# A change to a kernel

A Trainium2 kernel in raw Bass. Each change is traced through the code before it is run; then its result is given, and at the end why.

## The inputs

From the reference program:

~~~python
kernel_name = 'mk_gnn_ffn_d2_gnn_r8_2711c7'
~~~

The reference program's inputs, by name, type and shape:

~~~text
x: float32 [12500, 256]
src: int32 [212500]
dst: int32 [212500]
L0_gnn_W: float32 [256, 256]
L0_gnn_att_src: float32 [4, 64]
L0_gnn_att_dst: float32 [4, 64]
L0_gnn_bias: float32 [256]
L0_ffn_Wr: float32 [256, 8]
L0_ffn_br: float32 [8]
L0_ffn_W1: float32 [8, 256, 256]
L0_ffn_b1: float32 [8, 256]
L0_ffn_g1: float32 [8, 256]
L0_ffn_be1: float32 [8, 256]
L0_ffn_m1: float32 [8, 256]
L0_ffn_v1: float32 [8, 256]
L0_ffn_W2: float32 [8, 256, 256]
L0_ffn_b2: float32 [8, 256]
L0_ffn_g2: float32 [8, 256]
L0_ffn_be2: float32 [8, 256]
L0_ffn_m2: float32 [8, 256]
L0_ffn_v2: float32 [8, 256]
L0_ffn_Wo: float32 [8, 256, 256]
L0_ffn_bo: float32 [8, 256]
L1_gnn_W: float32 [256, 256]
L1_gnn_att_src: float32 [8, 32]
L1_gnn_att_dst: float32 [8, 32]
L1_gnn_bias: float32 [256]
L1_gnn_gamma: float32 [256]
L1_gnn_beta: float32 [256]
L1_ffn_W_gat: float32 [256, 16]
L1_ffn_att_src: float32 [4, 4]
L1_ffn_att_dst: float32 [4, 4]
L1_ffn_b_gat: float32 [16]
L1_ffn_ln_gamma: float32 [16]
L1_ffn_ln_beta: float32 [16]
L1_ffn_W1: float32 [4, 256, 512]
L1_ffn_b1: float32 [4, 512]
L1_ffn_W2: float32 [4, 512, 256]
L1_ffn_b2: float32 [4, 256]
L1_ffn_edge_index: int32 [2, 131072]
~~~

## The kernel

This version passes the check below. Parts that the changes do not touch are left out, as marked.

~~~python
from contextlib import ExitStack
import concourse.bass as bass
from concourse import mybir
ALU = mybir.AluOpType
ACT = mybir.ActivationFunctionType
AX = mybir.AxisListType
F32 = mybir.dt.float32
I32 = mybir.dt.int32
P = 128
NODES, DIM = 12500, 256
NB = -(-NODES // P)
CHUNK = 4
# ... lines 13 to 15 left out
KC = DIM // P
# ... lines 17 to 19 left out
KEY = 1 << 29
END = (1 << 30) - (1 << 15)
LOW = -1.0e30
SLOPE = 0.2
FLOOR = -200.0
LN_EPS = 1e-5
BN_EPS = 1e-3
# ... lines 27 to 33 stand in the diff
    def __init__(self, nc, stage):
        self.nc, self.stage, self.stack, self.sems = nc, stage, ExitStack(), []
    def __enter__(self):
        self.stack.__enter__()
        return self
    def __exit__(self, *e):
        if e[0] is None and self.sems:
# ... lines 41 to 44 left out
    def sb(self, name, shape, dt=F32):
        return self.stack.enter_context(self.nc.sbuf_tensor(f"{self.stage}_{name}", list(shape), dt))
    def ps(self, name, shape, dt=F32):
        return self.stack.enter_context(self.nc.psum_tensor(f"{self.stage}_{name}", list(shape), dt))
    def sem(self, name):
        self.sems.append(self.nc.alloc_semaphore(f"{self.stage}_{name}"))
        return self.sems[-1]
class Link:
    def __init__(self, eng, sem, base=0):
        self.eng, self.sem, self.base, self.n = eng, sem, base, 0
# ... lines 55 to 85 left out
def sort_keys(nc, K, name, src, dst, keys, tag, own, tables):
# ... lines 87 to 99 left out
    with Ctx(nc, name) as c:
# ... lines 101 to 116 left out
        with nc.Block() as block:
# ... lines 118 to 131 left out
            def _(dve):
# ... lines 133 to 178 left out
                tables.scale(dve, 0)
                own_moves = 0
                for j in range(1, PB + 1):
# ... lines 182 to 202 left out
                    for k in range(LB - 1, -1, -1):
                        exchange(apart(M, 1 << k))
                        if k == LB // 2 and j < PB:
                            tables.scale(dve, j)
# ... lines 207 to 227 left out
class FirstTables:
    SLOTS, LOT, STORES = 7, 8, 4
    def __init__(self, nc, K, name, xin, ws, table, copies):
# ... lines 231 to 235 left out
        self.done = [p.stop for p in self.pairs]
    def place(self, c):
        L, C = self.LOT, self.ws.shape[2]
        self.x = [c.sb(f"x{s}", [P, 2, DIM]) for s in range(2 * L)]
        self.xn = [c.sb(f"xn{s}", [P, 2, DIM]) for s in range(L)]
        self.xT = [c.sb(f"xT{h}", [P, KC, 2, P]) for h in range(2)]
# ... lines 242 to 249 left out
        (self.counted, self.var_ready, self.sd_ready, self.inverted, self.scaled, self.xn_ready, self.xT_ready,
         self.xT_copied, self.h_ready, self.h_copied) = (c.sem(n) for n in (
             "counted", "var_ready", "sd_ready", "inverted", "scaled", "xn_ready", "xT_ready", "xT_copied", "h_ready",
             "h_copied"))
    def load(self, sp):
        self.copies(sp)
        for n in range(self.N):
            s = n % len(self.x)
            if n >= len(self.x):
                sp.wait_ge(self.xn_ready, n - len(self.x) + 1)
# ... lines 260 to 282 left out
    def scale(self, dve, slot):
        nc, h, w = self.nc, slot % 2, 2 * len(self.pairs[slot])
        if slot >= 2:
            dve.wait_ge(self.xn_ready, self.done[slot - 2])
# ... lines 287 to 292 left out
    def even(self, act):
        nc, ST = self.nc, self.STORES
        def root(slot):
            w, h = 2 * len(self.pairs[slot]), slot % 2
            act.wait_ge(self.var_ready, self.done[slot])
            nc.scalar.activation(self.sd[h][:, 0:w, :], self.mv[h][:, 0:w, 1:2], ACT.Sqrt, bias=self.K["eps"][:, 0:1])\
                .then_inc(self.sd_ready, 1)
        def norm(slot):
            h = slot % 2
            act.wait_ge(self.scaled, slot + 1)
            if slot:
                act.wait_ge(self.xT_ready, self.done[slot - 1])
            for n in self.pairs[slot]:
                for j in range(2):
                    q = (n % self.LOT) * 2 + j
                    m = nc.scalar.activation(self.xn[n % self.LOT][:, j, :], self.x[n % len(self.x)][:, j, :],
                                             ACT.Identity, bias=self.off[h][:, q, :], scale=self.rstd[h][:, q, :])
                m.then_inc(self.xn_ready, 1)
        def copy_xT(n):
# ... lines 312 to 314 left out
            nc.scalar.copy(self.xT[n % 2][:, :, :, :], self.xTp[n % 2][:, :, :, :]).then_inc(self.xT_copied, 1)
# ... lines 316 to 335 left out
    def multiply(self, pe, slot):
        nc, pairs = self.nc, self.pairs[slot]
        def turn(n):
            pe.wait_ge(self.xn_ready, n + 1)
            if n >= 2:
                pe.wait_ge(self.xT_copied, n - 1)
            for k in range(KC):
                for j in range(2):
                    mm = nc.tensor.transpose(self.xTp[n % 2][:, k, j, :], self.xn[n % self.LOT][:, j, k * P:(k + 1) * P],
                                             self.K["ident"][:, :])
            mm.then_inc(self.xT_ready, 1)
        def rows(n):
# ... lines 348 to 350 left out
            for j in range(2):
                for k in range(KC):
                    mm = nc.tensor.matmul(self.hp[j][:, 0:self.ws.shape[2]], self.xT[n % 2][:, k, j, :], self.ws[:, k, :],
# ... lines 354 to 361 left out
class RouterOrder:
# ... lines 363 to 394 left out
    def keep(self, sp):
# ... lines 396 to 403 left out
        sp.dma_start(self.firstc[:, :], self.firsts.partition_broadcast(P)).then_inc(self.firsts_in, 16)
# ... lines 405 to 438 left out
    def vector(self, dve, banks):
        nc, K, keys, M = self.nc, self.K, self.keys, self.M
        tt, ts = nc.vector.tensor_tensor, nc.vector.tensor_scalar
        link = Link(dve, self.made)
# ... lines 443 to 467 left out
        link.n = 2
# ... lines 469 to 536 left out
        def count_below(a, b, width, near):
            less = near if width == SEP else self.less.rearrange("p (b s) -> p b s", s=width)
            link(tt(less, near, target[:, a:b].unsqueeze(2).to_broadcast([P, b - a, width]), ALU.is_lt))
# ... lines 540 to 542 left out
        for piece in range(self.PIECES):
            size = NB // self.PIECES
            count_below(piece * size, (piece + 1) * size, P,
                        self.firstc[:, :].unsqueeze(1).to_broadcast([P, size, P]))
# ... lines 547 to 581 left out
class EdgeSums:
# ... lines 583 to 625 left out
        dst, dstf, inner, before = self.dst, self.dstf, self.lone, self.run
        link = Link(dve, self.ready)
# ... lines 628 to 649 left out
        link(nc.vector.scalar_tensor_tensor(out=tmpn[:, :], in0=self.start[:, :], scalar=-1.0,
                                            in1=self.count[:, :], op0=ALU.add, op1=ALU.add))
# ... lines 652 to 656 left out
    LOTS, AHEAD = 8, 4
# ... lines 658 to 685 left out
    def weigh(self, act, g, n):
        act.wait_ge(self.diff_ready, g + 1)
        self.nc.scalar.activation(self.diff[:, :, 0:n, :], self.diff[:, :, 0:n, :], ACT.Exp).then_inc(self.exp_ready, 1)
# ... lines 689 to 692 left out
        link = Link(dve, self.piece, g * (self.HIGHS + self.SUMS))
# ... lines 694 to 706 left out
        link(nc.vector.scalar_tensor_tensor(out=score, in0=score, scalar=SLOPE, in1=score, op0=ALU.mult, op1=ALU.max))
# ... lines 708 to 720 left out
        link = Link(dve, self.piece, g * (self.HIGHS + self.SUMS) + self.HIGHS)
# ... lines 722 to 824 left out
def edge_layout(nc, K, name, keys, cols, lay, lasts, arena, table, slot, room, landed):
    KB = cols // P
    assert keys.shape[1] == cols and KB % 4 == 0
    with Ctx(nc, name) as c:
# ... lines 829 to 842 left out
        before = c.sb("before", [P, 1])
# ... lines 844 to 858 left out
        here, there, after = nodef[:, 1:cols + 1], nodef[:, 0:cols], nodef[:, 2:cols + 2]
        with nc.Block() as block:
            @block.sync
            def _(sp):
# ... lines 863 to 866 left out
                sp.dma_start(reach, lay["reach"].partition_broadcast(P)).then_inc(reach_in, 16)
# ... lines 868 to 890 left out
            def _(act):
# ... lines 892 to 896 left out
                nc.scalar.activation(ends[:, :, :, :], ends[:, :, :, :], ACT.Copy, scale=LOW).then_inc(scaled, 1)
# ... lines 898 to 996 left out
def sum_messages(nc, K, name, tiles, H, table, lay, sums, room, more, beside, landed, begun=0):
    W, R, D, G, T = DIM + H, DIM + 2 * H, DIM // H, H // 4, SPAN
    N = tiles // T
    LOTS, LEAD, BANKS, RING = T // LOT, 4, 6, 4
    HEAD = T // 2
    STEPS = 19
    WC, AC = slice(DIM, DIM + H), slice(DIM, DIM + 2 * H)
    HELD = LOTS
    assert tiles % T == 0 and N % 2 == 1 and H % 4 == 0 and BANKS == LEAD + 2 and LOTS % RING == 0
    with Ctx(nc, name) as c:
# ... lines 1007 to 1012 left out
        row = lambda u: now[u // LOT % HELD][:, u % LOT, :]
# ... lines 1014 to 1043 left out
        held = [c.sem(f"held{s}") for s in range(HELD)]
        METAS = 1 + P // T + 1
        with nc.Block() as block:
            @block.sync
            def _(sp):
# ... lines 1049 to 1086 left out
                for s in range(HELD):
                    sp.wait_ge(held[s], N * LOTS // HELD * 16)
# ... lines 1089 to 1216 left out
            def _(dve):
# ... lines 1218 to 1221 left out
                def weigh(s, a, k, turn):
                    done = lambda n: dve.wait_ge(weighed, k * STEPS + n)
# ... lines 1224 to 1322 left out
                def message(a, k, u):
# ... lines 1324 to 1326 left out
                    tt(m, m, weight[:, u, :].unsqueeze(2).to_broadcast([P, H, D]), ALU.mult).then_inc(msg_ready, 1)
                def add(a, k, u):
                    before = row((u - 1) % T)
                    dve.wait_ge(added, k * T + u + BANKS)
                    if u == 0:
                        dve.wait_ge(fixed, k + 1)
                        for cs, w in ((slice(0, DIM), D), (WC, 1)):
                            m = stt(out=carried[:, cs].rearrange("p (h d) -> p h d", h=H),
                                    in0=fixp[:, 0:H].unsqueeze(2).to_broadcast([P, H, w]), scalar=1.0,
# ... lines 1336 to 1339 left out
                    if u % LOT == 0:
                        s = u // LOT % HELD
                        if u // LOT < HELD:
                            if k > 0:
                                dve.wait_ge(held[s], k * (LOTS // HELD * 16))
                        else:
                            dve.wait_ge(held[s], k * (LOTS // HELD * 16) + 16 * (u // LOT // HELD))
# ... lines 1347 to 1349 left out
                def early(a, k):
                    for u in range(HEAD):
                        message(a, k, u)
                        if u == 1:
                            weigh(17, a, k, None)
                        if u >= LEAD:
                            add(a, k, u - LEAD)
                def both(o, a, k, turn):
                    for s in range(HEAD):
                        weigh(s, a, k, turn)
                        message(o, k - 1, HEAD + s)
                        add(o, k - 1, HEAD - LEAD + s)
                    for u in range(LEAD):
                        message(a, k, u)
                        if u == 1:
                            weigh(17, a, k, None)
# ... lines 1366 to 1374 left out
                for s in range(HEAD):
                    weigh(s, 0, 0, 0)
# ... lines 1377 to 1386 left out
                for s in range(HEAD):
                    weigh(s, 0, N - 1, N // 2)
# ... lines 1389 to 1416 left out
def begin(nc, c, x, xp, arena, fill, layers):
# ... lines 1418 to 1424 left out
    with Ctx(nc, "begin") as s:
# ... lines 1426 to 1433 left out
        with nc.Block() as block:
            @block.sync
            def _(sp):
                for w, att_src, att_dst, ws, at, F, att, prod in work:
                    sp.dma_start(ws[:, :, at:at + F], w.rearrange("(k p) f -> p k f", p=P)).then_inc(loaded, 16)
                    for q, a in enumerate((att_src, att_dst)):
                        sp.dma_start(att[:, q, :], a.rearrange("h d -> (h d)").partition_broadcast(P))\
                          .then_inc(loaded, 16)
            @block.vector
            def _(dve):
# ... lines 1444 to 1446 left out
                for w, att_src, att_dst, ws, at, F, att, prod in work:
                    H = att_src.shape[0]
                    for q, o in ((0, 0 if at else F), (1, at + F if at else F + H)):
                        link(nc.vector.tensor_tensor(prod, ws[:, :, at:at + F],
                                                     att[:, q, :].unsqueeze(1).to_broadcast([P, KC, F]), ALU.mult))
# ... lines 1452 to 1461 left out
def node_tables(nc, K, name, xin, ws, table, bias):
# ... lines 1463 to 1465 left out
    with Ctx(nc, name) as c:
        x = [c.sb(f"x{s}", [P, 2, DIM]) for s in range(XS)]
        xn = [c.sb(f"xn{h}", [P, 2, DIM]) for h in range(2)]
        xT = [c.sb(f"xT{h}", [P, KC, 2, P]) for h in range(2)]
# ... lines 1470 to 1478 left out
        (var_ready, sd_ready, scaled, off_ready, xn_ready, xT_ready, xT_copied, h_ready, h_copied, counted, more_in,
         blank) = (
            c.sem(n) for n in ("var_ready", "sd_ready", "scaled", "off_ready", "xn_ready", "xT_ready", "xT_copied",
# ... lines 1482 to 1486 left out
        with nc.Block() as block:
            @block.sync
            def _(sp):
                for n in range(N):
                    if n >= XS:
                        sp.wait_ge(xn_ready, n - XS + 1)
                    sp.dma_start(x[n % XS][:, :, :], xv[:, 2 * n:2 * n + 2, :]).then_inc(x_in[n % XS], 16)
                    if n == 0:
                        sp.dma_start(more[:, 0:DIM], bias.partition_broadcast(P)).then_inc(more_in, 16)
            @block.vector
            def _(dve):
# ... lines 1498 to 1511 left out
                def scale(n):
                    h = n % 2
                    dve.wait_ge(sd_ready, n + 1)
                    if n >= 2:
                        dve.wait_ge(xn_ready, n - 1)
# ... lines 1517 to 1531 left out
                for n in range(N + 4):
                    if n < N:
                        spread(n)
                    if 0 <= n - 1 < N:
                        scale(n - 1)
# ... lines 1537 to 1546 left out
            def _(act):
# ... lines 1548 to 1551 left out
                def copy_xT(n):
                    act.wait_ge(xT_ready, n + 1)
                    nc.scalar.copy(xT[n % 2][:, :, :, :], xTp[n % 2][:, :, :, :]).then_inc(xT_copied, 1)
                def norm(n):
# ... lines 1556 to 1558 left out
                    for j in range(2):
                        m = nc.scalar.activation(xn[n % 2][:, j, :], x[n % XS][:, j, :], ACT.Identity,
                                                 bias=off[n % 2][:, j, :], scale=rstd[n % 2][:, j, :])
                    m.then_inc(xn_ready, 1)
# ... lines 1563 to 1570 left out
            def _(pe):
                def turn(n):
                    pe.wait_ge(xn_ready, n + 1)
                    for k in range(KC):
                        for j in range(2):
                            mm = nc.tensor.transpose(xTp[n % 2][:, k, j, :], xn[n % 2][:, j, k * P:(k + 1) * P],
                                                     K["ident"][:, :])
                    mm.then_inc(xT_ready, 1)
                def multiply(n):
# ... lines 1580 to 1582 left out
                    for j in range(2):
                        for k in range(KC):
                            mm = nc.tensor.matmul(hp[n % 2][j][:, 0:C], xT[n % 2][:, k, j, :], ws[:, k, :],
# ... lines 1586 to 1599 left out
def finish_and_route(nc, K, name, acc, H, xin, xout, gamma, ws, table, keep, arena, sums, start, count, fill, starti, turned):
# ... lines 1601 to 1604 left out
    KEPT = HELD * CHUNK // 2
    held = lambda n: acc[:, n % KEPT * 2:n % KEPT * 2 + 2, :]
    with Ctx(nc, name) as c:
# ... lines 1608 to 1617 left out
        xn = [arena[:, at + s * 2 * DIM:at + (s + 1) * 2 * DIM].rearrange("p (j d) -> p j d", j=2) for s in range(2)]
        xT = ring("xT", [P, KC, 2, P])
# ... lines 1620 to 1625 left out
        (par_in, inverted, divided, counted, var_ready, sd_ready, scaled, off_ready, normed, gained, done,
         counted2, var2_ready, sd2_ready, scaled2, off2_ready, xn_ready, xT_ready, xT_copied, h_ready, h_copied,
         kept, placed) = (c.sem(n) for n in (
             "par_in", "inverted", "divided", "counted", "var_ready", "sd_ready", "scaled", "off_ready",
             "normed", "gained", "done", "counted2", "var2_ready", "sd2_ready", "scaled2", "off2_ready", "xn_ready",
# ... lines 1631 to 1637 left out
        gains = par[:, :].unsqueeze(1).to_broadcast([P, 2, DIM])
        with nc.Block() as block:
            @block.sync
            def _(sp):
                def load(n):
                    sp.dma_start(x[n % R][:, :, :], xv[:, 2 * n:2 * n + 2, :]).then_inc(x_in[n % R], 16)
                sp.dma_start(par[:, :], gamma.partition_broadcast(P)).then_inc(par_in, 16)
                for n in range(R):
                    load(n)
                for n in range(R, N + LATE):
                    if n < N:
                        sp.wait_ge(done, n - R + 1)
                        load(n)
                    if 0 <= n - TURNED < N:
                        m = n - TURNED
                        sp.wait_ge(xT_copied, m + 1)
                        sp.dma_start(turned[m], xT[m % R][:, :, :, :].rearrange("p k j t -> p (k j t)"))\
# ... lines 1655 to 1680 left out
            def _(act):
# ... lines 1682 to 1685 left out
                def norm(n):
                    act.wait_ge(off_ready, n + 1)
                    if n >= R:
                        act.wait_ge(done, n - R + 1)
                    for j in range(2):
                        m = nc.scalar.activation(u[n % R][:, j, :], t[n % R][:, j, :], ACT.Identity,
                                                 bias=off[n % R][:, j, :], scale=rstd[n % R][:, j, :])
                    m.then_inc(normed, 1)
                def store(n):
                    act.wait_ge(done, n + 1)
# ... lines 1696 to 1700 left out
                def norm2(n):
# ... lines 1702 to 1704 left out
                    for j in range(2):
                        m = nc.scalar.activation(xn[n % 2][:, j, :], y[n % R][:, j, :], ACT.Identity,
                                                 bias=off2[n % R][:, j, :], scale=rstd2[n % R][:, j, :])
                    m.then_inc(xn_ready, 1)
                def copy_xT(n):
# ... lines 1710 to 1713 left out
                    nc.scalar.copy(xT[n % R][:, :, :, :], xTp[n % 2][:, :, :, :]).then_inc(xT_copied, 1)
# ... lines 1715 to 1724 left out
            def _(pe):
                def turn(n):
                    pe.wait_ge(xn_ready, n + 1)
                    if n >= 2:
                        pe.wait_ge(xT_copied, n - 1)
                    for k in range(KC):
                        for j in range(2):
                            mm = nc.tensor.transpose(xTp[n % 2][:, k, j, :], xn[n % 2][:, j, k * P:(k + 1) * P],
                                                     K["ident"][:, :])
                    mm.then_inc(xT_ready, 1)
                def multiply(n):
# ... lines 1736 to 1738 left out
                    for j in range(2):
                        for k in range(KC):
                            mm = nc.tensor.matmul(hp[n % 2][:, j, :], xT[n % R][:, k, j, :], ws[:, k, :],
# ... lines 1742 to 1749 left out
            def _(dve):
# ... lines 1751 to 1755 left out
                def divide(n):
# ... lines 1757 to 1759 left out
                    tt(heads(t[n % R][:, :, :]), heads(held(n)[:, :, 0:DIM]),
                       rden[:, 2 * n:2 * n + 2, :].unsqueeze(3).to_broadcast([P, 2, H, D]), ALU.mult)\
# ... lines 1762 to 1772 left out
                def scale(n):
# ... lines 1774 to 1782 left out
                def finish(n):
                    dve.wait_ge(x_in[n % R], 16 * (n // R + 1))
                    if n >= R:
                        dve.wait_ge(stored[n % R], 16 * (n // R))
                        dve.wait_ge(xn_ready, n - R + 1)
                    dve.wait_ge(gained, n + 1)
                    tt(y[n % R][:, :, :], u[n % R][:, :, :], x[n % R][:, :, :], ALU.add).then_inc(done, 1)
                def spread2(n):
                    dve.wait_ge(done, n + 1)
# ... lines 1792 to 1813 left out
                for n in range(N + 6):
                    for step, lag in ((divide, 0), (invert, -1), (spread, 1), (scale, 2), (gain, 3), (gather, 1), (offset, 2),
# ... lines 1816 to 1818 left out
def normalise(nc, K, dve, link, x, stats, mv, sd, rstd, xn, var_ready, sd_ready, passed, count, J):
# ... lines 1820 to 1825 left out
    m.then_inc(var_ready, 1)
    dve.wait_ge(sd_ready, count)
    link(nc.vector.reciprocal(rstd[:, 0:J, :], sd[:, 0:J, :]))
    for j in range(J):
        m = nc.vector.tensor_scalar(xn[:, j, :], x[:, j, :], mv[:, j, 0:1], rstd[:, j, :], ALU.subtract, ALU.mult)
    return m
def mixing_weights(nc, c, name, arena, wr, br, w1, b1, bn1, w2, b2, bn2, wo, bo):
# ... lines 1833 to 1843 stand in the diff
            loads.append((w["par"][:, l, q, :], d.rearrange("e (k p) -> p (e k)", p=P)))
    w["loads"] = len(loads)
    def issue(sp):
        with nc.allow_non_contiguous_dma("features of a parameter go to the partitions"):
            for o, d in loads:
                sp.dma_start(o, d).then_inc(w["w_in"], 16)
        for q, d in enumerate((w1, w2, wo)):
            sp.dma_start(big[q].rearrange("p (g h) -> p g h", h=DIM), d.rearrange("e (k p) h -> p (e k) h", p=P))\
# ... lines 1852 to 1858 stand in the diff
    NT = CHUNK * P
    YPC = 2 * NE
    LINKS, XLINKS, AHEAD = 6, 6, 2
    at = lambda i, J: slice(i % HELD * CHUNK, i % HELD * CHUNK + J)
    with Ctx(nc, name) as c:
        scale, shift = c.sb("scale", [P, 2, NE, KC]), c.sb("shift", [P, 2, NE, KC])
        x, xn = (c.sb(n, [P, CHUNK, DIM]) for n in ("x", "xn"))
        par_a, rden = c.sb("bias", [P, DIM]), c.sb("rden", [P, CHUNK, H])
        par_b = c.sb("beta", [P, DIM])
        chunks = w["rest"][:, 0:5 * KC * NT].rearrange("p (q k t) -> p q k t", q=5, k=KC)
        xT, h1s, h2s = chunks[:, 0, :, :], [chunks[:, 1 + j, :, :] for j in range(2)], [chunks[:, 3 + j, :, :] for j in range(2)]
# ... lines 1870 to 1875 stand in the diff
        yp = [c.ps(f"yp{m}", [P, 2, DIM]) for m in range(2)]
        tp = [c.ps(f"tp{m}", [P, CHUNK, P]) for m in range(2)]
        (par_ready, root_ready, x_in, var_ready, sd_ready, xn_ready, xT_ready, xT_copied, logits_ready,
         scores_ready, exp_ready, biased, h1_ready, h1_done, h2_ready, h2_done, y_ready,
         y_used, x_used, ysum_ready, stored, passed, ch, normalised, bias_in, raised,
         lifted_out) = (c.sem(n) for n in (
             "par_ready", "root_ready", "x_in", "var_ready", "sd_ready", "xn_ready", "xT_ready", "xT_copied",
# ... lines 1883 to 1888 stand in the diff
            @block.sync
            def _(sp):
# ... lines 1891 to 1896 stand in the diff
                    sp.dma_start(x[:, 0:J, :], xv[:, bass.ds(i * CHUNK + CHUNK, J), :]).then_inc(x_in, 16)
                for i in range(0, order.chunks):
                    load(i)
                order.keep(sp)
                for i in range(order.chunks, NCH - 2):
                    load(i)
                load(NCH - 2, LAST)
                order.starts(sp)
            @block.gpsimd
            def _(pool):
                def store(i, J=CHUNK):
# ... lines 1908 to 1911 left out
                    nc.gpsimd.tensor_tensor(rows, rows, par_b[:, :].unsqueeze(1).to_broadcast([P, J, DIM]), ALU.add)\
# ... lines 1913 to 1915 left out
                def fetch(i):
                    if i >= HELD:
                        pool.wait_ge(lifted_out, 16 * (i - HELD + 1))
# ... lines 1919 to 1943 left out
            def _(act):
                act.wait_ge(w_in, 16 * w["loads"])
                nc.scalar.activation(scale[:, :, :, :], par[:, :, 4, :, :], ACT.Sqrt, bias=K["bneps"][:, 0:1])\
# ... lines 1947 to 1952 left out
                def copy_xT(i, J=CHUNK):
                    for k in range(KC):
                        act.wait_ge(xT_ready, i * KC + k + 1)
                        nc.scalar.copy(xT[:, k, 0:J * P], tp[k][:, 0:J, :].rearrange("p a b -> p (a b)"))\
                          .then_inc(xT_copied, 1)
                def step(i, J, later):
                    for e in range(NE):
                        for l, (pp, hs, ready, done) in enumerate(((h1p, h1s, h1_ready, h1_done),
                                                                   (h2p, h2s, h2_ready, h2_done))):
                            for m in range(KC):
                                act.wait_ge(ready, i * (NE * KC) + e * KC + m + 1)
                                nc.scalar.activation(hs[e % 2][:, m, 0:J * P], pp[m][:, 0:J * P], ACT.Relu,
                                                     bias=shift[:, l, e, m:m + 1], scale=scale[:, l, e, m:m + 1])\
                                  .then_inc(done, 1)
                            if e == 0 and l == 0:
                                act.wait_ge(scores_ready, i + 1)
                                nc.scalar.activation(wgt[:, 0:J, :], wgt[:, 0:J, :], ACT.Exp).then_inc(exp_ready, 1)
                            if e == NE - 1 and l == 0 and later:
                                copy_xT(i + 1, later)
                        if e == 1 and later:
                            root(i + 1, later)
# ... lines 1974 to 1980 left out
            def _(pe):
                pe.wait_ge(w_in, 16 * w["loads"])
                def turn(i, J=CHUNK):
                    pe.wait_ge(xn_ready, i + 1)
                    for k in range(KC):
                        for j in range(J):
                            mm = nc.tensor.transpose(tp[k][:, j, :], xn[:, j, k * P:(k + 1) * P], K["ident"][:, :])
# ... lines 1988 to 1995 left out
                                                  rhs[:, k, 0:J * P], start=(k == 0), stop=(k == KC - 1))
                        mm.then_inc(ready, 1)
                def open_chunk(i, J):
                    pe.wait_ge(xT_copied, i * KC + KC)
                    arrived(0, i)
                    layer(h1p, w1s, 0, xT, h1_ready, J)
                def step(i, J, later, level=None):
# ... lines 2003 to 2020 stand in the diff
                            open_chunk(i + 1, later)
                        if e == NE - 2 and later:
                            if level is not None:
                                pe.wait_ge(order.emptied, level + 1)
                            turn(i + 1, later)
                        pe.wait_ge(h2_done, i * (NE * KC) + (e + 1) * KC)
                        if e == 0:
# ... lines 2028 to 2036 left out
                        if level is not None and e in (0, 5):
                            order.turn(pe, tp, level * 2 + (1 if e == 0 else 2))
# ... lines 2039 to 2051 left out
            def _(dve):
# ... lines 2053 to 2055 left out
                link(nc.vector.reciprocal(scale[:, :, :, :], scale[:, :, :, :]))
                for l in range(2):
                    link(nc.vector.tensor_tensor(scale[:, l, :, :], scale[:, l, :, :], par[:, l, 1, :, :], ALU.mult))
                    link(nc.vector.tensor_tensor(shift[:, l, :, :], par[:, l, 0, :, :], par[:, l, 3, :, :],
                                                 ALU.subtract))
                    link(nc.vector.tensor_tensor(shift[:, l, :, :], shift[:, l, :, :], scale[:, l, :, :], ALU.mult))
# ... lines 2062 to 2064 left out
                def normal(i, J=CHUNK):
# ... lines 2066 to 2070 left out
                    link(nc.vector.tensor_tensor(heads(rows), heads(rows),
                                                 share.unsqueeze(3).to_broadcast([P, J, H, D]), ALU.mult))
                    dve.wait_ge(bias_in, 32)
                    link(nc.vector.tensor_tensor(rows, rows, par_a[:, :].unsqueeze(1).to_broadcast([P, J, DIM]), ALU.add))
                    dve.wait_ge(x_in, i * 16 + 16)
                    link(nc.vector.tensor_tensor(rows, rows, x[:, 0:J, :], ALU.add))
                    dve.sem_inc(x_used, 1)
# ... lines 2078 to 2091 stand in the diff
                    dve.wait_ge(exp_ready, i + 1)
                    link(nc.vector.tensor_reduce(tot[:, 0:J], w, AX.X, ALU.add))
                    link(nc.vector.reciprocal(tot[:, 0:J], tot[:, 0:J]))
                    link(nc.vector.tensor_tensor(w, w, tot[:, 0:J].unsqueeze(2).to_broadcast([P, J, NE]), ALU.mult))
                    for e in range(NE):
                        dve.wait_ge(y_used, now(e))
                        for j in range(J):
                            row = rows[:, j, :]
                            m = nc.vector.scalar_tensor_tensor(out=row, in0=bos[:, e, :], scalar=wgt[:, j, e:e + 1],
# ... lines 2101 to 2103 left out
                        for q in range(Q):
                            dve.wait_ge(y_ready, i * YPC + Q * e + q + 1)
                            for j in range(2 * q, 2 * q + 2):
                                row = rows[:, j, :]
                                m = nc.vector.scalar_tensor_tensor(out=row, in0=yp[q][:, j % 2, :],
                                                                   scalar=wgt[:, j, e:e + 1], in1=row,
                                                                   op0=ALU.mult, op1=ALU.add)
                            m.then_inc(y_used, 1)
                            if q == 0 and 0 < e < NE - 1 and not looped:
# ... lines 2113 to 2124 stand in the diff
                for i in range(last + 1, last + 3):
                    step(i, CHUNK, CHUNK, True)
                step(last + 3, CHUNK, CHUNK)
                step(last + 4, CHUNK, CHUNK, True)
                step(last + 5, CHUNK, LAST, True)
                step(NCH - 1, LAST, 0)
                assert next(ordering, True)
def expert_weights(nc, c, name, arena, w1, b1, w2, b2):
    NE, _, HID = w1.shape
# ... lines 2134 to 2138 left out
    w = {"w1s": parts[0].rearrange("p (e k h) -> p e k h", e=NE, k=KC),
         "w2s": parts[1].rearrange("p (e k h) -> p e k h", e=NE, k=HC),
         "b2s": parts[2].rearrange("p (e d) -> p e d", e=NE), "b1s": c.sb(f"{name}b1s", [P, NE * HC]),
         "w_in": c.sem(f"{name}w_in"), "rest": arena[:, at:]}
    loads = [(parts[0].rearrange("p (g h) -> p g h", h=HID), w1.rearrange("e (k p) h -> p (e k) h", p=P)),
             (parts[1].rearrange("p (g h) -> p g h", h=DIM), w2.rearrange("e (k p) h -> p (e k) h", p=P)),
             (parts[2], b2.rearrange("e d -> (e d)").partition_broadcast(P)),
             (w["b1s"][:, :], b1.rearrange("e (k p) -> p (e k)", p=P))]
    w["loads"] = len(loads)
    def issue(sp):
        with nc.allow_non_contiguous_dma("features of a bias go to the partitions"):
            for o, d in loads:
                sp.dma_start(o, d).then_inc(w["w_in"], 16)
    return w, issue
def expert_outputs(nc, K, name, turned, z, w, edges, room):
    w1s, w2s, b2s, w_in = w["w1s"], w["w2s"], w["b2s"], w["w_in"]
    NE, HC = w1s.shape[1], w2s.shape[2]
    NT = CHUNK * P
# ... lines 2157 to 2160 left out
    xT = [t.rearrange("p (k t) -> p k t", k=KC) for t in (w["rest"][:, at:at + KC * NT], room[:, 0:KC * NT])]
    HALF_T = NT // 2
    with Ctx(nc, name) as c:
# ... lines 2164 to 2171 left out
        with nc.Block() as block:
            @block.sync
            def _(sp):
                def load(i, J):
                    for q in range(J // 2):
                        sp.dma_start(xT[i % 2][:, :, q * HALF_T:(q + 1) * HALF_T],
# ... lines 2178 to 2181 left out
                def step(i, J, later, g=None):
                    if later:
                        if i > 0:
                            sp.wait_ge(h_ready, i * (NE * HC))
                        load(i + 1, later)
# ... lines 2187 to 2210 left out
            def _(act):
                def step(i, J, g=None):
                    for e in range(NE):
# ... lines 2214 to 2218 left out
                        if e == 2 and g is not None:
                            edges.weigh(act, g, edges.G)
                edges.keep_nodes(act)
                act.wait_ge(w_in, 16 * w["loads"])
# ... lines 2223 to 2228 left out
            def _(pe):
                def arrived(i, J):
                    pe.wait_ge(xT_in[i % 2], 16 * (CHUNK // 2) * (i // 2) + 16 * (J // 2))
                def hidden(i, e, J):
                    for m in range(HC):
                        pe.wait_ge(h_done, i * (NE * HC) + e * HC + m + 1)
                        for k in range(KC):
                            mm = nc.tensor.matmul(hp[m][:, 0:J * P], w1s[:, e, k, m * P:(m + 1) * P], xT[i % 2][:, k, 0:J * P],
                                                  start=(k == 0), stop=(k == KC - 1))
                        mm.then_inc(h_ready, 1)
                def step(i, J, later):
                    Q = J // 2
                    for e in range(NE):
                        if e + 1 < NE:
                            hidden(i, e + 1, J)
                        elif later:
                            arrived(i + 1, later)
                            hidden(i + 1, 0, later)
# ... lines 2247 to 2255 left out
                pe.wait_ge(w_in, 16 * w["loads"])
# ... lines 2257 to 2263 left out
            def _(dve):
# ... lines 2265 to 2267 left out
                dve.wait_ge(w_in, 16 * w["loads"])
                def step(i, J, g=None, pair=None, half=0):
                    Q = J // 2
                    for e in range(NE):
                        dve.wait_ge(z_free, i * NE + e + 1)
                        for q in range(Q):
                            dve.wait_ge(y_ready, i * (2 * NE) + Q * e + q + 1)
                            nc.vector.tensor_tensor(zs[e % 2][:, 2 * q:2 * q + 2, :], yp[q][:, :, :],
                                                    b2s[:, e, :].unsqueeze(1).to_broadcast([P, 2, DIM]), ALU.add)\
# ... lines 2277 to 2293 left out
def choose_and_sum(nc, K, name, rsum, endi, has, H, NE, asn, adn, hn, bias, gamma, beta, xin, z, out, arena):
# ... lines 2295 to 2299 left out
    with Ctx(nc, name) as c:
# ... lines 2301 to 2320 left out
        (par_in, score_ready, own_ready, var_ready, sd_ready, top_ready, exp_ready, ch, gated, spread_ready, begun, summed,
         done) = (
            c.sem(n) for n in ("par_in", "score_ready", "own_ready", "var_ready", "sd_ready", "top_ready",
                               "exp_ready", "ch", "gated", "spread_ready", "begun", "summed", "done"))
# ... lines 2325 to 2329 left out
        with nc.Block() as block:
            @block.sync
            def _(sp):
                for q, a in enumerate((bias, gamma, beta)):
                    sp.dma_start(par[:, q, :], a.partition_broadcast(P)).then_inc(par_in, 16)
# ... lines 2335 to 2349 left out
            def _(pe):
                for n in range(N):
# ... lines 2352 to 2354 left out
                    if n >= YS:
                        pe.wait_ge(done, n - YS + 1)
# ... lines 2357 to 2362 left out
            def _(act):
                def weigh(q, n):
                    act.wait_ge(score_ready, 2 * q + 1)
                    nc.scalar.activation(own[:, 0:n, :], own[:, 0:n, :], ACT.Exp).then_inc(own_ready, 1)
                    act.wait_ge(score_ready, 2 * q + 2)
                    nc.scalar.activation(old[:, 0:n, :], old[:, 0:n, :], ACT.Exp).then_inc(own_ready, 1)
                    act.wait_ge(var_ready, q + 1)
                    nc.scalar.activation(var[:, 0:n, :], var[:, 0:n, :], ACT.Sqrt, bias=K["eps"][:, 0:1], scale=1.0 / F)\
                      .then_inc(sd_ready, 1)
                    act.wait_ge(top_ready, q + 1)
                    nc.scalar.activation(sc[:, 0:n, :], sc[:, 0:n, :], ACT.Exp, scale=1.0 / H).then_inc(exp_ready, 1)
                def store(n):
                    s = n % YS
                    act.wait_ge(done, n + 1)
# ... lines 2377 to 2381 left out
                def widen(part, n):
# ... lines 2383 to 2385 left out
                    for j in range(2):
                        for e in range(1, NE):
                            m = nc.scalar.activation(diag[n % DS][:, j, e - 1, :], K["ident"][:, :], ACT.Identity,
                                                     scale=gate[:, 2 * n + j, e:e + 1])
                    m.then_inc(spread_ready, 1)
                for q, (a, b) in enumerate(PARTS):
                    weigh(q, b - a)
# ... lines 2393 to 2401 left out
            def _(dve):
                link = Link(dve, ch)
                tt, ts, stt = nc.vector.tensor_tensor, nc.vector.tensor_scalar, nc.vector.scalar_tensor_tensor
                def choose(part, a, b):
                    n = b - a
                    wide = lambda t, w: t.to_broadcast([P, n, w])
                    param = lambda q: par[:, q, :].unsqueeze(1).to_broadcast([P, n, F])
                    heads = lambda t: t.rearrange("p b (h e) -> p b h e", h=H)
                    spread = lambda t: t.unsqueeze(3).to_broadcast([P, n, H, NE])
# ... lines 2411 to 2415 left out
                    link(tt(got, got, has[:, a:b].unsqueeze(2).to_broadcast([P, n, X]), ALU.mult))
                    link(tt(high, high, none[:, a:b].unsqueeze(2).to_broadcast([P, n, H]), ALU.add))
# ... lines 2418 to 2446 left out
                    against = lambda t: t.unsqueeze(2).to_broadcast([P, n, NE, NE])
                    of = lambda t: t.unsqueeze(3).to_broadcast([P, n, NE, NE])
# ... lines 2449 to 2451 left out
                    link(tt(level, level, lower[:, :, :].unsqueeze(1).to_broadcast([P, n, NE, NE]), ALU.mult))
# ... lines 2453 to 2464 left out
                def begin(n):
                    s = n % XS
                    dve.wait_ge(x_in[s], 32 * (n // XS + 1))
                    if n >= YS:
                        dve.wait_ge(done, n - YS + 1)
# ... lines 2470 to 2473 left out
                def add(n):
# ... lines 2475 to 2478 left out
                    tt(y[n % YS][:, :, :], part0[n % YS][:, :, :], rest[n % YS][:, :, :], ALU.add).then_inc(done, 1)
# ... lines 2480 to 2492 left out
def gnn_two_layers(nc, a, out):
    def dram(name, shape, dt=F32):
        return nc.dram_tensor(name, shape, dt).ap()
    with Ctx(nc, "k") as c:
# ... lines 2497 to 2499 left out
        H, NE = a["L1_ffn_att_src"].shape
# ... lines 2501 to 2512 left out
        mixing, load_mixing = mixing_weights(
            nc, c, "f0", arena, a[f + "Wr"], a[f + "br"], a[f + "W1"], a[f + "b1"],
            tuple(a[f + n] for n in ("g1", "be1", "m1", "v1")), a[f + "W2"], a[f + "b2"],
            tuple(a[f + n] for n in ("g2", "be2", "m2", "v2")), a[f + "Wo"], a[f + "bo"])
        f = "L1_ffn_"
        experts, load_experts = expert_weights(nc, c, "f1", arena, a[f + "W1"], a[f + "b1"], a[f + "W2"], a[f + "b2"])
# ... lines 2519 to 2536 left out
        with Ctx(nc, "g0") as g:
# ... lines 2538 to 2541 left out
            acc = g.sb("acc", [P, HELD * CHUNK, DIM + heads[0]])
# ... lines 2543 to 2557 left out
        with Ctx(nc, "g1") as g:
            node_tables(nc, K, "g1nt", xs[2], wide[1], htab[1], a["L1_gnn_bias"])
            acc = g.sb("acc", [P, HELD * CHUNK, DIM + heads[1]])
            sum_messages(nc, K, "g1sm", tiles, heads[1], htab[1], lay, sums[1],
                         acc[:, :, :].rearrange("p b w -> p (b w)"), experts["rest"], load_experts,
# ... lines 2563 to 2565 left out
        with Ctx(nc, "r") as r:
# ... lines 2567 to 2572 left out
            with Ctx(nc, "re") as e:
                edges = EdgeSums(nc, K, e, rcols, H, F, table, rsorted, rstart, rcount, nodes, made, fill,
                                 rsum, endi, has)
                expert_outputs(nc, K, "f1", turned, z, experts, edges, room)
# ... lines 2577 to 2601 left out
~~~

## The check

Each version is built for the chip and then run in the instruction-level simulator with its race detector on. The run must end, and the outputs must be finite and agree with the reference within bounds. A version can fail by a data race, a semaphore race, a deadlock, NaN or inf, wrong values, a read of memory that it has not written, or a refusal by the build. The simulator fills memory that was never written with NaN and refuses most reads of bytes that still belong to an earlier tile.

## Change 1, to the kernel above

~~~diff
--- before.py
+++ after.py
@@ -27,7 +27,7 @@
 HALF = 8
 BODY = 2 * HALF
 LOT = 4
-HELD = 21
+HELD = 20
 SPAN = 32
 EARLY = 20
 class Ctx:
@@ -1833,11 +1833,11 @@
     NE = w1.shape[0]
     size = NE * KC * DIM
     big = [arena[:, q * size:(q + 1) * size] for q in range(3)]
-    w = {"wrs": c.sb(f"{name}wrs", [P, KC, NE]), "brs": c.sb(f"{name}brs", [P, NE]), "bos": c.sb(f"{name}bos", [P, NE, DIM]),
+    w = {"wr": wr, "brs": c.sb(f"{name}brs", [P, NE]), "bos": c.sb(f"{name}bos", [P, NE, DIM]),
          "par": c.sb(f"{name}par", [P, 2, 5, NE * KC]), "w_in": c.sem(f"{name}w_in"), "big_in": [c.sem(f"{name}big_in{q}") for q in range(3)],
          "rest": arena[:, 3 * size:],
          "big": [t.rearrange("p (e k h) -> p e k h", e=NE, k=KC) for t in big]}
-    loads = [(w["wrs"][:, :, :], wr.rearrange("(k p) e -> p k e", p=P)), (w["brs"][:, :], br.partition_broadcast(P)),
+    loads = [(w["brs"][:, :], br.partition_broadcast(P)),
              (w["bos"][:, :, :].rearrange("p e d -> p (e d)"), bo.rearrange("e d -> (e d)").partition_broadcast(P))]
     for l, arrays in enumerate(((b1,) + bn1, (b2,) + bn2)):
         for q, d in enumerate(arrays):
@@ -1852,7 +1852,7 @@
               .then_inc(w["big_in"][q], 16)
     return w, issue
 def mix_experts(nc, K, name, acc, H, bias, xin, xout, beta, lifted, w, order, sums):
-    wrs, brs, bos, w_in = w["wrs"], w["brs"], w["bos"], w["w_in"]
+    brs, bos, w_in = w["brs"], w["bos"], w["w_in"]
     w1s, w2s, wos = w["big"]
     NE = brs.shape[1]
     par = w["par"][:, :, :, :].rearrange("p l q (e k) -> p l q e k", k=KC)
@@ -1870,6 +1870,8 @@
         D = DIM // H
         stats, mv = c.sb("stats", [P, CHUNK, 6]), c.sb("mv", [P, CHUNK, 2])
         sd, rstd = c.sb("sd", [P, CHUNK, 1]), c.sb("rstd", [P, CHUNK, 1])
+        wrs = c.sb("wrs", [P, DIM, NE])
+        logits, products = c.sb("logits", [P, CHUNK, NE]), c.sb("products", [P, 2, DIM])
         wgt, top, tot = c.sb("wgt", [P, CHUNK, NE]), c.sb("top", [P, CHUNK]), c.sb("tot", [P, CHUNK])
         h1p = [c.ps(f"h1p{m}", [P, NT]) for m in range(KC)]
         h2p = [c.ps(f"h2p{m}", [P, NT]) for m in range(KC)]
@@ -1883,6 +1885,7 @@
              "logits_ready", "scores_ready", "exp_ready", "biased", "h1_ready", "h1_done",
              "h2_ready", "h2_done", "y_ready", "y_used", "x_used", "ysum_ready", "stored", "passed",
              "ch", "normalised", "bias_in", "raised", "lifted_out"))
+        wr_in = c.sem("wr_in")
         xv = xin.rearrange("(b p) d -> p b d", p=P)
         ov, lv = (t.rearrange("(b p) d -> p b d", p=P) for t in (xout, lifted))
         with nc.Block() as block:
@@ -1891,6 +1894,8 @@
                 sp.dma_start(x[:, :, :], xv[:, 0:CHUNK, :]).then_inc(x_in, 16)
                 sp.dma_start(par_a[:, :], bias.partition_broadcast(P)).then_inc(bias_in, 16)
                 sp.dma_start(par_b[:, :], beta.partition_broadcast(P)).then_inc(bias_in, 16)
+                sp.dma_start(wrs[:, :, :].rearrange("p d e -> p (d e)"), w["wr"].rearrange("d e -> (d e)").partition_broadcast(P))\
+                  .then_inc(wr_in, 16)
                 order.load(sp)
                 def load(i, J=CHUNK):
                     sp.wait_ge(x_used, i + 1)
@@ -2003,18 +2008,11 @@
                     Q = J // 2
                     def free(e, q):
                         pe.wait_ge(y_used, i * YPC + e * Q + q + (1 if Q == 2 or e == 0 else 2))
-                    for j in range(J):
-                        for k in range(KC):
-                            mm = nc.tensor.matmul(tp[0][:, 0, j * NE:(j + 1) * NE], xT[:, k, j * P:(j + 1) * P],
-                                                  wrs[:, k, :], start=(k == 0), stop=(k == KC - 1))
-                    mm.then_inc(logits_ready, 1)
                     for e in range(NE):
                         pe.wait_ge(h1_done, i * (NE * KC) + (e + 1) * KC)
                         if e == 0:
                             arrived(1, i)
                         layer(h2p, w2s, e, h1s[e % 2], h2_ready, J)
-                        if e == 0:
-                            pe.wait_ge(scores_ready, i + 1)
                         if e + 1 < NE:
                             layer(h1p, w1s, e + 1, xT, h1_ready, J)
                         elif later:
@@ -2078,14 +2076,25 @@
                     normalise(nc, K, dve, link, rows, stats, mv, sd, rstd, xn, var_ready, sd_ready, passed, i + 1,
                               J).then_inc(xn_ready, 1)
                     assert link.n == XLINKS
+                def weigh(i, J, experts):
+                    dve.wait_ge(xn_ready, i + 1)
+                    for e in experts:
+                        for j in range(J):
+                            done = i * NE * CHUNK + (e if e > 1 else 1 - e) * J + j
+                            if done >= 2:
+                                dve.wait_ge(logits_ready, done - 1)
+                            nc.vector.tensor_tensor_reduce(out=products[:, done % 2, :], in0=xn[:, j, :], in1=wrs[:, :, e],
+                                                           scale=1.0, scalar=0.0, op0=ALU.mult, op1=ALU.add,
+                                                           accum_out=logits[:, j, e:e + 1])\
+                                .then_inc(logits_ready, 1)
                 def step(i, J, later, looped=False):
                     link = Link(dve, ch, i * LINKS + base)
                     Q = J // 2
                     w, now = wgt[:, 0:J, :], lambda n: i * YPC + n * Q + 2
                     rows = acc[:, at(i, J), 0:DIM]
-                    dve.wait_ge(logits_ready, i + 1)
-                    link(nc.vector.tensor_tensor(w, tp[0][:, 0, 0:J * NE].rearrange("p (j e) -> p j e", e=NE),
-                                                 brs[:, :].unsqueeze(1).to_broadcast([P, J, NE]), ALU.add))
+                    dve.wait_ge(logits_ready, i * NE * CHUNK + NE * J)
+                    link(nc.vector.tensor_tensor(w, logits[:, 0:J, :], brs[:, :].unsqueeze(1).to_broadcast([P, J, NE]),
+                                                 ALU.add))
                     link(nc.vector.tensor_reduce(top[:, 0:J], w, AX.X, ALU.max))
                     link(nc.vector.tensor_tensor(w, w, top[:, 0:J].unsqueeze(2).to_broadcast([P, J, NE]), ALU.subtract))
                     dve.sem_inc(scores_ready, 1)
@@ -2113,12 +2122,16 @@
                                 next(ordering, None)
                         if e == 0 and later:
                             normal(i + 1, later)
+                        elif later:
+                            weigh(i + 1, later, (e, 0) if e == 1 else (e,))
                     dve.wait_ge(y_used, now(NE))
                     dve.sem_inc(ysum_ready, 1)
                     assert link.n == LINKS
                 assert NE == order.SLOTS + 2
                 ordering = order.vector(dve, tp)
                 normal(0)
+                dve.wait_ge(wr_in, 16)
+                weigh(0, CHUNK, (1, 0) + tuple(range(2, NE)))
                 last = order.chunks
                 for i in range(last + 1):
                     step(i, CHUNK, CHUNK)
~~~

### Trace

1. The diff, hunk by hunk.
   - `HELD` goes from 21 to 20. It sizes `acc` (`HELD * CHUNK` blocks) and sets the slots in `at`, `fetch` and `KEPT`.
   - `mixing_weights` drops the `wrs` tile and its load and keeps the DRAM operand as `w["wr"]`.
   - `mix_experts` stops unpacking `wrs`.
   - It adds `wrs [P, DIM, NE]`, `logits [P, CHUNK, NE]` and `products [P, 2, DIM]`.
   - It adds semaphore `wr_in` and a broadcast DMA on sync.
   - PE loses the router matmuls into `tp[0]`, their increment, and the wait on `scores_ready`.
   - DVE gains `weigh`; the first link of `step` reads `logits`; `weigh` is called at e >= 1 and once before the loop.

2. Does `w_in` still reach its count? `w["loads"] = len(loads)` follows the shorter list. ACT and PE wait `16 * w["loads"]`, so the threshold falls with the load. `wrs` moves to `wr_in`: one DMA adds 16, and DVE waits 16 before the first `weigh`. Both counts agree.

3. Is the new layout right? The DMA flattens `wr` as `d e -> (d e)` and gives every partition the whole matrix. The destination is `p (d e)`, DIM*NE elements on both sides. `wrs[:, :, e]` is then column e over d = 0..255, with step NE. `xn[:, j, :]` holds features 0..255 of one node per partition. The old product split d into `(k p)` and contracted `xT`, a copy of the transposed `xn`; it is the same dot product. The accumulator lands in `logits[:, j, e]`, and the bias link reads `[P, J, NE]` against a matching broadcast.

4. Is `tensor_tensor_reduce` legal here? Both inputs are fp32 in SBUF from partition 0, so they start in the same quadrant, which avoids the hang in the Trainium skill's VectorE page. The output and accumulator are fp32 SBUF. With scale 1.0, start 0.0, mult then add, the sum is the logit. No printed line elsewhere uses this builder call, so a small builder risk stays.

5. Numbers of `done`, taking NE = 8.
   - Chunk 0, J=4: e=1 gives 0..3, e=0 gives 4..7, e=2 gives 8..11, e=7 gives 28..31. The issue order `(1, 0) + range(2, NE)` is exactly ascending.
   - Chunk 1 in step 0: e=0 runs `normal(1)`, e=1 runs `(1, 0)` for 32..39, then e=2..7 for 40..63.
   - Chunk 24 with J=2: the base is 768, then 768,769 for e=1, 770,771 for e=0, up to 783.
   - The step waits are 32, 64 and 24*32+16 = 784. Every total is reached and none exceeded early, since `weigh(i+1)` is issued after the wait of step i.

6. Are two writes of one `products` slot ordered? Instruction `done` uses slot `done % 2` and first waits `logits_ready >= done - 1`, which instruction `done-2` satisfies. For done=2 the wait is 1, met by instruction 0. For 32 it is 31, met by instruction 30. No instruction reads `products`. That pair is ordered by a semaphore rather than by program order, as the VectorE page requires for dependent operations.

7. Can `logits` be overwritten while read? Step i reads it in its first `link`. The following links and the wait on `exp_ready`, which needs the later `scores_ready`, precede `weigh(i+1)` at e=1. The body of `Link.__call__` is left out, but the second link depends on `w` from the first and uses the same chain. Separately, `exp_ready` is waited on before any new write, and `scores_ready` is raised by `dve.sem_inc` after the subtract link.

8. `xn` gained a reader on DVE. Writer: `normalise` for i+1, signalled by `xn_ready`. `weigh` waits `xn_ready >= i + 1` for its own chunk, so the read follows the write. For the next overwrite, `normal(i+2)` runs in step i+1 at e=0, after `logits_ready` reached the full count of chunk i+1. All reducing reads have completed.

9. The old `logits_ready` came from PE after `turn(i)`, so it also protected `xn` from being overwritten during the transposes. What protects that now? `turn(i)` raises `xT_ready` KC times. ACT's `copy_xT(i)` waits `i * KC + k + 1` for both. PE's `open_chunk` waits `xT_copied` before `h1_ready`. ACT waits that `h1_ready`, then does the Exp that raises `exp_ready`. DVE waits `exp_ready, i + 1` before `normal(i+1)`. The transposes are therefore complete before `xn` is rewritten. The hidden `passed` lines are not needed for this.

10. PE's removed `scores_ready` wait: whom did it guard? It kept later PE writes to `tp[0]` off the logits DVE was reading. That read is gone. The remaining writers are `turn` and `order.turn`. At e=0, `order.turn` follows `open_chunk`, whose `xT_copied` wait covers both of ACT's reads of `tp`. An earlier level's DVE reads of `tp` are behind `order.emptied, level + 1` before `turn(i+1)`. The e=5 turn uses the order's own semaphores; its body is left out and is unchanged.

11. Could `order.turn` have relied on `scores_ready` for its SBUF operand made by DVE? Its own waits are not printed. In the visible part, `free` at e=0 with q=1 waits `y_used, i * YPC + 2`, the same value DVE waits at `now(0)`, meaning all of step i-1's outputs are used. Its call is in left-out lines, so a small uncertainty remains.

12. Other removed paths: does anyone else lose a wait? `scores_ready` is still awaited by ACT with i+1, and DVE still increments it once per step. `h1p` reuse is guarded by `h1_done`, and `yp` by `free`. Neither used the removed wait.

13. Deadlock? DVE in step i needs y of e, then issues `weigh(i+1)`, which needs only its own `xn_ready` and `logits_ready`. PE's `turn(i+1)` at e=NE-2 needs `xn_ready` from e=0. ACT's root at e=1 serves `normal`. No added wait points at a later event. The last step has `later` 0, so no `weigh` is made. Link counts stay 6.

14. `HELD` = 20. `at` gives slots 0..19, and chunk 20 reuses slot 0. `fetch(20)` waits `lifted_out >= 16`, the first store's completion; `fetch(24)` waits 80. Stores precede such fetches as long as the lookahead is small (`AHEAD` is 2), though the pool loop is left out. In `finish_and_route` `KEPT` becomes 40 pairs, still whole chunks, N = 49. `sum_messages` redefines `HELD = LOTS` locally, so its ring still has `LOTS` slots.

15. Space: with NE = 8 the mixing stage adds 8192 + 2048 + 128 bytes, drops 64, and `acc` gives back 4*(256+H)*4, about 4.2 KB. The net is about +6 KB per partition. The total cannot be formed, since the arena width is left out. Whether the arena views taken from the smaller `acc` still fit is equally unseen.

16. Weighing. No printed line yields a race, missed count or wrong value. The riskiest new access is DVE overwriting `xn` after PE's transposes, with the old PE increment gone; `dve.wait_ge(exp_ready, i + 1)` closes it. Remaining risk lies in space and in hidden `order.turn` waits. The forecast is a pass.

Verdict before the run: it passes the check (chance of passing: 77 in 100).

### Result

The version passed the check. It also gave the right result on a Trainium2 chip.

## Why change 1 passed

A near version failed with a data race:

~~~text
RaceCondition: Single-core race (core 0)
WRITE(f0_junk) without proper synchronization with prior op WRITE(f0_junk) which is DVE instruction #5909, but this WRITE is only synchronized with DVE instructions through #5908.
Prior Instruction I-36670 : DVE TENSOR_TENSOR_REDUCE wait:S[f0_xn_ready]>=1 out=[dt.float32@f0_junk_set:[[256, 128], [1, 256]], dt.float32@f0_logits_set:[[32, 128], [1, 1]]] in=[dt.float32@f0_xn_set:[[1024, 128], [1, 256]], dt.float32@f0_wrs_set:[[2048, 128], [8, 256]], 0, 1] isa_opcode=174 verify=True op_name=TENSOR_TENSOR_REDUCE rd1_en=True subdim=0 shape=CustomDveShape.TTSS imm2=0.0 row=1 perf_max=0 stateful=False 
[cut]
~~~

From that version to this one:

~~~diff
--- before.py
+++ after.py
@@ -1872,5 +1872,5 @@
         sd, rstd = c.sb("sd", [P, CHUNK, 1]), c.sb("rstd", [P, CHUNK, 1])
         wrs = c.sb("wrs", [P, DIM, NE])
-        logits, junk = c.sb("logits", [P, CHUNK, NE]), c.sb("junk", [P, DIM])
+        logits, products = c.sb("logits", [P, CHUNK, NE]), c.sb("products", [P, 2, DIM])
         wgt, top, tot = c.sb("wgt", [P, CHUNK, NE]), c.sb("top", [P, CHUNK]), c.sb("tot", [P, CHUNK])
         h1p = [c.ps(f"h1p{m}", [P, NT]) for m in range(KC)]
@@ -2081,9 +2081,11 @@
                     for e in experts:
                         for j in range(J):
-                            m = nc.vector.tensor_tensor_reduce(out=junk[:, :], in0=xn[:, j, :], in1=wrs[:, :, e], scale=1.0,
-                                                               scalar=0.0, op0=ALU.mult, op1=ALU.add,
-                                                               accum_out=logits[:, j, e:e + 1])
-                    if e == NE - 1:
-                        m.then_inc(logits_ready, 1)
+                            done = i * NE * CHUNK + (e if e > 1 else 1 - e) * J + j
+                            if done >= 2:
+                                dve.wait_ge(logits_ready, done - 1)
+                            nc.vector.tensor_tensor_reduce(out=products[:, done % 2, :], in0=xn[:, j, :], in1=wrs[:, :, e],
+                                                           scale=1.0, scalar=0.0, op0=ALU.mult, op1=ALU.add,
+                                                           accum_out=logits[:, j, e:e + 1])\
+                                .then_inc(logits_ready, 1)
                 def step(i, J, later, looped=False):
                     link = Link(dve, ch, i * LINKS + base)
@@ -2091,5 +2093,5 @@
                     w, now = wgt[:, 0:J, :], lambda n: i * YPC + n * Q + 2
                     rows = acc[:, at(i, J), 0:DIM]
-                    dve.wait_ge(logits_ready, i + 1)
+                    dve.wait_ge(logits_ready, i * NE * CHUNK + NE * J)
                     link(nc.vector.tensor_tensor(w, logits[:, 0:J, :], brs[:, :].unsqueeze(1).to_broadcast([P, J, NE]),
                                                  ALU.add))
@@ -2130,5 +2132,5 @@
                 normal(0)
                 dve.wait_ge(wr_in, 16)
-                weigh(0, CHUNK, range(NE))
+                weigh(0, CHUNK, (1, 0) + tuple(range(2, NE)))
                 last = order.chunks
                 for i in range(last + 1):
~~~

The easiest place to break is the scratch output of the 32 reductions in a full chunk (NE is 8 by the message's `wrs` stride). Nothing reads that output, but each reduction writes it.

The near version gave all of them one tile, `out=junk[:, :]`, and raised `logits_ready` once per chunk. The message names a `f0_junk` write after a `f0_junk` write: the prior op is DVE instruction #5909, and the later write is synchronized only through #5908. The printed prior instruction waits only on `f0_xn_ready`. The later one is cut off; it is likely the next reduction in `weigh`. The deciding rule is the message's: queue order on DVE does not order two writes of the same bytes.

Here `products[:, done % 2, :]` alternates two slots. `dve.wait_ge(logits_ready, done - 1)` demands completion through instruction `done - 2`, the slot's previous writer, and every reduction increments. The count works only if issue order is ascending: `(1, 0) + tuple(range(2, NE))` gives 0 to 31, matching the `(e, 0) if e == 1` calls later. `NE * J` in the wait of `step` then covers every logit, up to 784 for the last chunk.

`xn` is safe too: `dve.wait_ge(exp_ready, i + 1)` follows ACT's copies of the transposes, and the full `logits_ready` count follows the reductions.

The trace in hindsight. The forecast was right. Steps 5 and 6 decided it: ascending `done` values and the wait two back. Recounting gives the same numbers: 32..39, 40..63, 768..783, 784.

Step 6 is false in "as the VectorE page requires for dependent operations". That page speaks of a same-engine read-after-write; the `products` pair is write-after-write, and the message supplies that rule.

Step 16 ranked `xn` as riskiest, while the near version broke on the scratch tile, which step 6 had closed.

Left-out lines carried the body of `Link` in step 7, `order.turn` and `order.emptied` in steps 10 and 11, the pool loop in step 14 and the space total in step 15. The pass settles those, and the legality doubt of step 4, for the simulator; the separate chip run gave the right result. The near version on a chip: not run.

To carry over. When matmuls are replaced by a run of VectorE reductions that share a scratch output, check that each write of a slot waits for the completion of that slot's previous writer, even if nothing reads it. Check also that the counted order equals the issue order.
